# A change to a kernel

A Trainium2 kernel in Tile for eight cores. Each change is traced through the code before it is run; then its result is given, and at the end why.

## The inputs

From the reference program:

~~~python
kernel_name = 'mk_adj_resnorm_d2_adj_r2_957858'
~~~

The reference program's inputs, by name, type and shape, before any split over the cores:

~~~text
x: bfloat16 [16, 512, 512]
adj: bfloat16 [16, 512, 512]
L0_gnn_router_w: bfloat16 [512, 4]
L0_gnn_router_b: bfloat16 [4]
L0_gnn_expert_w: bfloat16 [4, 512, 512]
L0_gnn_bn_gamma: bfloat16 [4, 512]
L0_gnn_bn_beta: bfloat16 [4, 512]
L1_gnn_Wq: bfloat16 [512, 512]
L1_gnn_Wk: bfloat16 [512, 512]
L1_gnn_Wv: bfloat16 [512, 512]
L1_gnn_Wo: bfloat16 [512, 512]
~~~

## The kernel

This version passes the check below. Parts that the changes do not touch are left out, as marked.

~~~python
import contextlib
from collections import deque
import numpy as np
import concourse.bass as bass
from concourse import mybir
from concourse.kernels.custom_comms.operand import get_peer_info
from concourse.libnrt import ArmIdentity
F32 = mybir.dt.float32
BF16 = mybir.dt.bfloat16
I32 = mybir.dt.int32
AF = mybir.ActivationFunctionType
ALU = mybir.AluOpType
AX = mybir.AxisListType
PE = mybir.EngineType.PE
POOL = mybir.EngineType.Pool
ACT = mybir.EngineType.Activation
DVE = mybir.EngineType.DVE
SP = mybir.EngineType.SP
NB = 2
N = 512
D = 512
T = 4
NE = 4
NH = 16
HD = 32
BN_EPS = 1e-5
LN_EPS = 1e-5
LMID = 20.0
LDEV = 60.0
NG = 2 * T + 2
ADJ2 = 225.0
GROUPS = [list(range(8))]
def input_shard_spec():
    return {
        "x": (("core_a", "core_b", "hbm"), None, None),
        "adj": (("core_a", "core_b", "hbm"), None, None),
    }
def kernel(tc, ins, outs):
    nc = tc.nc
    x, adj, out = ins["x"], ins["adj"], outs[0]
    pid = nc.sync.partition_id()
    ident_np = np.eye(128, dtype=np.float32)
    sel_np = np.zeros((128, 16), np.float32)
# ... lines 44 to 46 left out
    sel_np[8:16, 9] = 1.0
    sel_np[:, 10:14] = np.arange(4)[None, :]
    ident_d = nc.inline_tensor(ident_np, "ident_f32")
    sel_d = nc.inline_tensor(sel_np, "sel_f32")
    pa_of = {}
    for k in range(128):
        a = ArmIdentity(k, n=128)
        pa_of[a.logical] = a.pa
    with contextlib.ExitStack() as st:
        cp = st.enter_context(tc.sbuf_pool(name="const", bufs=1))
        wp = st.enter_context(tc.sbuf_pool(name="work", bufs=1))
        pp = st.enter_context(tc.sbuf_pool(name="probs", bufs=2))
        sp = st.enter_context(tc.sbuf_pool(name="small", bufs=2))
        ps = st.enter_context(tc.psum_pool(name="ps", bufs=5))
        po = st.enter_context(tc.psum_pool(name="po", bufs=2))
        pf = st.enter_context(tc.psum_pool(name="pf", bufs=1))
        def bank(dt=F32):
            return ps.tile([128, 512 if dt == F32 else 1024], dt, name="s", tag="s")
        def olbank(dt=F32):
            return po.tile([128, 512 if dt == F32 else 1024], dt, name="ol", tag="ol")
        def fbank():
            return pf.tile([128, 512], F32, name="f", tag="f")
# ... lines 69 to 72 left out
        xn = [wp.tile([128, T, D], BF16, name=f"xn{b}", tag=f"A{b}") for b in range(NB)]
        an = [wp.tile([128, T, N], BF16, name=f"an{b}", tag=f"B{b}") for b in range(NB)]
        identf = cp.tile([128, 128], F32, name="identf")
        self32 = cp.tile([128, 16], F32, name="self32")
        rwb = cp.tile([128, T, NE], BF16, name="rwb")
        rbb = cp.tile([128, NE], BF16, name="rbb")
        gb = cp.tile([32, 128], BF16, name="gb")
        wraw = {}
        def load_w(w):
            wraw[w] = wp.tile([128, T, D], BF16, name=f"raw{w}", tag=f"R{w}")
            nc.sync.dma_start(out=wraw[w][:], in_=ins[f"L1_gnn_{w}"][:, :].rearrange("(t p) h -> p t h", p=128))
# ... lines 84 to 100 left out
        warm = cp.tile([128, 512], BF16, name="warm")
        nc.vector.memset(warm[:], 0.0)
        def warm_pe(n, mk=fbank):
            w = mk()
            for _ in range(n):
                nc.tensor.matmul(w[:], lhsT=warm[:, 0:128], rhs=warm[:], start=True, stop=True)
        warm_pe(6)
        ones_f = cp.tile([128, 128], F32, name="ones_f")
        nc.vector.memset(ones_f[:], 1.0)
        ones32 = cp.tile([128, 32], BF16, name="ones32")
        nc.vector.memset(ones32[:], 1.0)
        inv_d = cp.tile([128, 1], BF16, name="inv_d")
        nc.vector.memset(inv_d[:], 1.0 / D)
        eps = cp.tile([128, 1], F32, name="eps")
        nc.vector.memset(eps[:], LN_EPS)
        identb = cp.tile([128, 128], BF16, name="identb")
        nc.vector.tensor_copy(identb[:], identf[:])
        rwf = cp.tile([128, T, NE], F32, name="rwf")
        nc.vector.tensor_copy(rwf[:], rwb[:])
        def rsqrt_ln(dst, src):
            nc.scalar.activation(dst, src, AF.Ln, bias=eps[:])
        def rsqrt_exp(dst):
            nc.scalar.activation(dst, dst, AF.Exp, scale=-0.5)
        def rsqrt_eps(dst, src):
            rsqrt_ln(dst, src)
            rsqrt_exp(dst)
        xT = [wp.tile([128, T, N], BF16, name=f"xT{b}", tag=f"X{b}") for b in range(NB)]
        aT = [wp.tile([128, T, N], BF16, name=f"aT{b}", tag=f"D{b}") for b in range(NB)]
        eT = [wp.tile([128, T, N], BF16, name=f"eT{b}") for b in range(NB)]
        oT = [wp.tile([128, T, N], BF16, name=f"oT{b}", tag=f"Z{b}") for b in range(NB)]
        tT = [wp.tile([128, T, N], BF16, name=f"tT{b}", tag=f"F{b}") for b in range(NB)]
        wsel = [wp.tile([128, T, D], BF16, name=f"wsel{b}", tag=f"C{b}") for b in range(NB)]
        ST = cp.tile([128, NB, T, 2], F32, name="ST")
        xs = cp.tile([128, NB, T], F32, name="xs")
        sc = cp.tile([1, NB, NE], F32, name="sc")
        oh1 = cp.tile([1, NB, NE], F32, name="oh1")
        oh = cp.tile([128, NB, NE], F32, name="oh")
        idx = cp.tile([1, NB], I32, name="idx")
        iota = self32[:, 10:14]
        def transpose4(src, outs_, t_outer):
            order = [(t, h) for t in range(T) for h in range(T)] if t_outer else [(t, h) for h in range(T) for t in range(T)]
            for t, h in order:
                nc.tensor.transpose(
                    outs_[h][:, t * 128 : (t + 1) * 128], src[:, t, h * 128 : (h + 1) * 128], identb[:]
                )
        def x_transpose(b):
            tps = [bank(BF16), olbank(BF16), olbank(BF16), bank(BF16)]
            transpose4(xn[b], tps, False)
            for h in range(T):
                nc.scalar.activation(xT[b][:, h, :], tps[h][:, 0:512], AF.Copy, accum_out=xs[:, b, h : h + 1])
        def adj_transpose(b):
            tps = [bank(BF16), olbank(BF16), bank(BF16), olbank(BF16)]
            transpose4(an[b], tps, b == 0)
            for m in range(T):
                if m % 2 and b == 0:
                    nc.scalar.activation(aT[b][:, m, :], tps[m][:, 0:512], AF.Copy)
                else:
                    nc.vector.tensor_copy(aT[b][:, m, :], tps[m][:, 0:512])
        def route(b):
# ... lines 160 to 167 left out
            mx = sp.tile([1, 1], F32, name="mx")
            nc.vector.tensor_reduce(mx[:], sc[:, b, :], axis=AX.X, op=ALU.max)
            pen = sp.tile([1, NE], F32, name="pen")
            nc.vector.tensor_scalar(pen[:], sc[:, b, :], mx[:], 4.0, op0=ALU.is_lt, op1=ALU.mult)
            nc.vector.tensor_tensor(pen[:], pen[:], iota[0:1, :], op=ALU.add)
            mi = sp.tile([1, 1], F32, name="mi")
# ... lines 174 to 181 left out
            )
        def agg(b, hs=range(T), extra_dve=None):
            for h in hs:
                tps = bank()
                for m in range(T):
                    nc.tensor.matmul(
                        tps[:], lhsT=xn[b][:, m, h * 128 : (h + 1) * 128], rhs=aT[b][:, m, :],
                        start=m == 0, stop=m == T - 1,
                    )
                nc.vector.tensor_copy(tT[b][:, h, :], tps[:])
                if extra_dve:
                    extra_dve(h)
        def expert(b, extra_act=None, extra_dve=None):
            for k in range(T):
# ... lines 196 to 201 left out
                bs = sp.tile([128, 6], F32, name="bs")
# ... lines 203 to 209 left out
        rsw = {w: cp.tile([128, T], F32, name=f"rs{w}") for w in ("Wq", "Wk", "Wv")}
        def row_mean(w, t):
            junk = sp.tile([128, D], BF16, name="junk")
            nc.scalar.activation(junk[:], wraw[w][:, t, :], AF.Copy, scale=1.0 / D, accum_out=rsw[w][:, t : t + 1])
        def center(w, t):
            nc.vector.tensor_scalar(wraw[w][:, t, :], wraw[w][:, t, :], rsw[w][:, t : t + 1], None, op0=ALU.subtract)
        goodp = cp.tile([128, NG], F32, name="goodp")
        lacc = cp.tile([128, 256], F32, name="lacc")
        nc.gpsimd.memset(lacc[:], 0.0)
        aq = [wp.tile([128, 7, 1, N], BF16, name=f"aq{b}", tag=f"G{3 + b}") for b in range(NB)]
        def adj_square(b):
            for m in range(T):
                nc.gpsimd.tensor_tensor(aq[b][:, m, 0, :], aT[b][:, m, :], aT[b][:, m, :], op=ALU.mult)
        def adj_guard():
            f = fbank()
            for b in range(NB):
                for m in range(T):
                    for t in range(T):
                        nc.tensor.matmul(
                            f[:, b * T + t : b * T + t + 1], lhsT=aq[b][:, m, 0, t * 128 : (t + 1) * 128],
                            rhs=ones32[:, 0:1], start=b == 0 and m == 0 and t == 0,
                            stop=b == NB - 1 and m == T - 1 and t == T - 1,
                        )
            arow = cp.tile([128, 2 * T], F32, name="arow")
            nc.vector.tensor_copy(arow[:], f[:, 0 : 2 * T])
            nc.vector.tensor_scalar(goodp[:, 0 : 2 * T], arow[:], ADJ2, None, op0=ALU.is_le)
            nc.vector.scalar_tensor_tensor(
                goodp[:, 0 : 2 * T], arow[:], 0.0, goodp[:, 0 : 2 * T], op0=ALU.is_gt, op1=ALU.mult
            )
        def exp_adj(b):
            for h in range(2):
                nc.scalar.activation(eT[b][:, 2 * h : 2 * h + 2], aT[b][:, 2 * h : 2 * h + 2], AF.Exp, scale=2.0)
# ... lines 242 to 260 left out
        def gsel_compute():
# ... lines 262 to 264 left out
            for b in range(NB):
                gtmp = sp.tile([128, 2, T, NE], F32, name="gtmp")
# ... lines 267 to 273 left out
        gbT = cp.tile([128, 2, NE, T], F32, name="gbT")
        gsel = cp.tile([128, 2, NB, T], F32, name="gsel")
# ... lines 276 to 280 left out
        ohs = cp.tile([16, NE], F32, name="ohs")
        nc.vector.tensor_scalar(ohs[:], oh[0:16, 0, :], self32[0:16, 8:9], None, op0=ALU.mult)
        nc.vector.scalar_tensor_tensor(ohs[:], oh[0:16, 1, :], self32[0:16, 9:10], ohs[:], op0=ALU.mult, op1=ALU.add)
        oha = cp.tile([128, NE], F32, name="oha")
        with tc.collective(replica_groups=GROUPS, shared_outs=[oha[:]], sems=1) as cc:
            (recv,) = cc.sems
            inc = cc.remote_dma_broadcast_einops(oha[:], ohs[:], remote_sem=recv, repeat="R p f -> S (R p) f")
            cc.wait_inc(recv, inc, acquire=[oha[:]])
        expert(0, extra_act=lambda k: row_mean("Wv", k), extra_dve=lambda k: center("Wk", k))
        expert(1, extra_dve=lambda k: k < 1 and center("Wv", k))
        wT = {w: wp.tile([128, T, D], BF16, name=f"wT{w}") for w in ("Wq", "Wk", "Wv", "Wo")}
        def transpose_w(w, act=(1, 3), tiles=range(T)):
            for h in tiles:
                tp = bank(BF16)
                for t in range(T):
                    nc.tensor.transpose(tp[:, t * 128 : (t + 1) * 128], wraw[w][:, t, h * 128 : (h + 1) * 128], identb[:])
                if h in act:
                    nc.scalar.activation(wT[w][:, h, :], tp[:, 0:512], AF.Copy)
                else:
                    nc.vector.tensor_copy(wT[w][:, h, :], tp[:, 0:512])
        transpose_w("Wo", act=range(T))
        sq = cp.tile([128, NB, T], F32, name="sq")
# ... lines 303 to 306 left out
        stm = cp.tile([16, 128], F32, name="stm")
        nc.vector.tensor_copy(stm[:], sps[0:16, 0:128])
        sta = cp.tile([128, 128], F32, name="sta")
        with tc.collective(replica_groups=GROUPS, shared_outs=[sta[:]], sems=1) as cc:
            (recv,) = cc.sems
            inc = cc.remote_dma_broadcast_einops(sta[:], stm[:], remote_sem=recv, repeat="R p f -> S (R p) f")
            cc.wait_inc(recv, inc, acquire=[sta[:]])
        match = cp.tile([128, NB], F32, name="match")
        mtmp = cp.tile([128, NB, NE], F32, name="mtmp")
# ... lines 316 to 320 left out
        cps = olbank()
        nc.tensor.matmul(cps[:, 0:NB], lhsT=ones_f[:], rhs=match[:], start=True, stop=True)
        for t in range(1, T):
            center("Wv", t)
        transpose_w("Wk")
        cnt = cp.tile([128, NB], F32, name="cnt")
        rcnt = cp.tile([128, NB], F32, name="rcnt")
        nc.vector.tensor_scalar(cnt[:], cps[:, 0:NB], 0.125, 1.0 / N, op0=ALU.mult, op1=ALU.max)
        nc.vector.reciprocal(rcnt[:], cnt[:])
        nc.vector.tensor_tensor(match[:], match[:], rcnt[:], op=ALU.mult)
        selm = cp.tile([128, NB, 8], F32, name="selm")
# ... lines 332 to 336 left out
        transpose_w("Wv")
        pst = olbank()
        nc.tensor.matmul(pst[:, 0:16], lhsT=sta[:], rhs=selm[:].rearrange("p b c -> p (b c)"), start=True, stop=True)
        mv = pst[:, 0:16].rearrange("p (b t s) -> p b t s", b=NB, s=2)
        m2 = cp.tile([128, NB, T], F32, name="m2")
        mean = cp.tile([128, NB, T], F32, name="mean")
        nc.vector.tensor_copy(mean[:], mv[:, :, :, 0])
        nc.vector.tensor_tensor(m2[:], mv[:, :, :, 0], mean[:], op=ALU.mult)
        nc.vector.tensor_tensor(m2[:], mv[:, :, :, 1], m2[:], op=ALU.subtract)
        av = cp.tile([128, NB, T], F32, name="av")
        bv = cp.tile([128, NB, T], F32, name="bv")
        rsqrt_eps(av[:], m2[:])
        nc.vector.tensor_tensor(av[:], av[:], gsel[:, 0], op=ALU.mult)
        nc.vector.tensor_tensor(bv[:], mean[:], av[:], op=ALU.mult)
        nc.vector.tensor_tensor(bv[:], gsel[:, 1], bv[:], op=ALU.subtract)
        adj_guard()
        warm_pe(8, bank)
        chunks = [(0, 0, 2), (0, 2, 2), (1, 0, 2), (1, 2, 1), (1, 3, 1)]
        G = []
        ob = [wp.tile([128, T, D], BF16, name=f"ob{b}", tag=["RWv", "RWo"][b]) for b in range(NB)]
        oTn = [wp.tile([128, T, N], BF16, name=f"oTn{b}", tag=["RWq", "RWk"][b]) for b in range(NB)]
        zT = [wp.tile([128, T, N], BF16, name=f"zT{b}", tag=f"F{b}") for b in range(NB)]
        zs = [wp.tile([128, T, N], BF16, name=f"zs{b}", tag=f"C{b}") for b in range(NB)]
        qT = [wp.tile([128, T, N], BF16, name=f"qT{b}", tag=f"A{b}") for b in range(NB)]
        kT = [wp.tile([128, T, N], BF16, name=f"kT{b}", tag=f"B{b}") for b in range(NB)]
        V = [wp.tile([128, T, D], BF16, name=f"V{b}", tag=f"D{b}") for b in range(NB)]
        rstd = [cp.tile([128, T], F32, name=f"rstd{b}") for b in range(NB)]
        zq = {}
        ys = {}
        def y_tile(b, k):
            y = ys[b, k] = sp.tile([128, N], BF16, name="y", bufs=4)
            nc.scalar.activation(y[:], oT[b][:, k, :], AF.Relu, scale=av[:, b, k : k + 1], bias=bv[:, b, k : k + 1])
        zqt = wp.tile([128, 7, 2, N], BF16, name="zq", tag="G2")
        zq[0], zq[1] = zqt[:, 0:T, 0], zqt[:, 0:T, 1]
        def y_tile2(b, k, eng):
            y = ys[b, k] = sp.tile([128, N], BF16, name="y", bufs=4)
            eng.tensor_scalar(
                y[:], oT[b][:, k, :], av[:, b, k : k + 1], bv[:, b, k : k + 1], op0=ALU.mult, op1=ALU.add
            )
            eng.tensor_scalar_max(y[:], y[:], 0.0)
        def z_tile(b, k, eng, eng2):
            eng.tensor_tensor(zT[b][:, k, :], ys.pop((b, k))[:], xT[b][:, k, :], op=ALU.add)
            if eng2 is not None:
                eng2.tensor_tensor(zq[b][:, k, :], zT[b][:, k, :], zT[b][:, k, :], op=ALU.mult)
        def stats_mm(b, f, ks=range(T), first=True, last=True):
            for k in ks:
                for t in range(T):
                    for i, src in enumerate((zT[b], zq[b])):
                        nc.tensor.matmul(
                            f[:, 2 * t + i : 2 * t + i + 1], lhsT=src[:, k, t * 128 : (t + 1) * 128],
                            rhs=inv_d[:], start=first and k == ks[0] and t == 0 and i == 0,
                            stop=last and k == ks[-1] and t == T - 1 and i == 1,
                        )
        mzs, vzs = {}, {}
        def stats_dve(b, f):
            mz = f[:, 0 : 2 * T].rearrange("p (t i) -> p t i", i=2)
            mc = mzs[b] = cp.tile([128, T], F32, name=f"mz{b}")
            nc.vector.tensor_copy(mc[:], mz[:, :, 0])
            vz = vzs[b] = cp.tile([128, T], F32, name=f"vz{b}")
            nc.vector.tensor_tensor(vz[:], mz[:, :, 0], mc[:], op=ALU.mult)
            nc.vector.tensor_tensor(vz[:], mz[:, :, 1], vz[:], op=ALU.subtract)
        rbc = [wp.tile([128, N], F32, name=f"rbc{b}")[:] for b in range(NB)]
        late = cp.tile([128, 256], F32, name="late")[:]
        def bcast_mm(b, f):
            for t in range(T):
                nc.tensor.transpose(
                    f[:, t * 128 : (t + 1) * 128], rstd[b][:, t : t + 1].to_broadcast([128, 128]), identf[:]
                )
        def bcast_post(b, f):
            nc.vector.tensor_copy(rbc[b], f[:])
        def zscale(b):
            for k in range(T):
                nc.gpsimd.tensor_tensor(zs[b][:, k, :], zT[b][:, k, :], rbc[b], op=ALU.mult)
        def qk_mm(b, d, w, f):
            for h in range(T):
                nc.tensor.matmul(
                    f[:], lhsT=wT[w][:, h, d * 128 : (d + 1) * 128], rhs=zT[b][:, h, :], start=h == 0, stop=h == T - 1
                )
        def qk_post(b, d, w, f, rb=None, n=slice(0, N)):
            dst = qT if w == "Wq" else kT
            nc.vector.tensor_tensor(dst[b][:, d, n], f[:, n], (rbc[b] if rb is None else rb)[:, n], op=ALU.mult)
        def v_mm(b, t, f):
            for h in range(T):
                nc.tensor.matmul(
                    f[:], lhsT=zT[b][:, h, t * 128 : (t + 1) * 128], rhs=wT["Wv"][:, h, :], start=h == 0, stop=h == T - 1
                )
        def v_post(b, t, f):
            nc.vector.tensor_scalar(V[b][:, t, :], f[:], rstd[b][:, t : t + 1], None, op0=ALU.mult)
        def wo_mm(b, t, f, ds=range(T), first=True, last=True):
            for d in ds:
                nc.tensor.matmul(
                    f[:], lhsT=oTn[b][:, d, t * 128 : (t + 1) * 128], rhs=wT["Wo"][:, d, :],
                    start=first and d == ds[0], stop=False if not last else d == ds[-1],
                )
        def res_mm(b, t, f):
            for k in range(T):
                nc.tensor.matmul(
                    f[:, k * 128 : (k + 1) * 128], lhsT=zs[b][:, k, t * 128 : (t + 1) * 128], rhs=identb[:],
                    start=k == 0, stop=False,
                )
        lnv = {}
        def ln_copy(b, t, f):
            z2 = lnv[b, t] = sp.tile([128, D], F32, name="z2"), sp.tile([128, 3], F32, name="mvt")
            nc.vector.tensor_copy(z2[0][:], f[:])
        def ln_stats(b, t, src=None):
            z2, mvt = lnv[b, t]
            bs = sp.tile([128, 6], F32, name="lbs")
            nc.vector.bn_stats(bs[:], z2[:])
            nc.vector.bn_aggr(mvt[:, 0:2], bs[:])
        def ln_act(b, t):
            mvt = lnv[b, t][1]
            rsqrt_eps(mvt[:, 2:3], mvt[:, 1:2])
        def ln_out(b, t):
            z2, mvt = lnv.pop((b, t))
            nc.vector.tensor_scalar(
                ob[b][:, t, :], z2[:], mvt[:, 0:1], mvt[:, 2:3], op0=ALU.subtract, op1=ALU.mult
            )
        outv = out[:, :, :].rearrange("(r b) (t p) c -> b p r t c", b=NB, p=128)
        def send(i, cc, recv=None):
            recv = cc.sems[i] if recv is None else recv
            g = G[i]
            b, t0, nt = chunks[i]
            for arm in tc.SwitchCoreId([POOL], n=128):
                r = arm.logical % 8
                base = arm.logical - r
                root = pa_of[base]
                if r == 0:
                    total = 0
                    for s in range(1, 8):
                        total += get_peer_info(pa_of[base + s], root).peer_dma_mask.bit_count()
                    cc.wait_entry_barrier(synchronizes=[g[:]])
                    cc.wait_inc(recv, total, acquire=[g[:]])
                else:
                    info = get_peer_info(arm.pa, root)
                    cc.remote_dma(
                        g[:, r - 1].rearrange("p t c -> p (t c)"),
                        ob[b][:, t0 : t0 + nt, :].rearrange("p t c -> p (t c)"),
                        remote_sem=recv, pid=info.peer_pid, routing_id=info.peer_routing_id,
                        dma_engine_mask=info.peer_dma_mask,
                    )
            nc.sync.dma_start(out=outv[b, :, 0, t0 : t0 + nt], in_=ob[b][:, t0 : t0 + nt, :], cond=pid == 0)
            for t in range(nt):
                nc.sync.dma_start(out=outv[b, :, 1:8, t0 + t], in_=g[:, :, t], cond=pid == 0)
        plan, early, dve_jobs, act_jobs = {}, {}, {}, {}
        def run_pe(g):
            if g not in plan:
                warm_pe(2)
            for mm, post, mk in plan.pop(g, []):
                f = mk()
                mm(f)
                early.setdefault(g, []).append(lambda post=post, f=f: post(f, g))
        def run(jobs, g):
            for fn in jobs.pop(g, []):
                fn()
        def unit(g, mm, post, mk=fbank):
            plan.setdefault(g, []).append((mm, post, mk))
        def qk_unit(g, b, d, w, mk=fbank):
            unit(g, lambda f: qk_mm(b, d, w, f), lambda f, g: qk_post(b, d, w, f), mk)
        def v_unit(g, b, t, mk=fbank):
            unit(g, lambda f: v_mm(b, t, f), lambda f, g: v_post(b, t, f), mk)
        def act_rsqrt(g, dst, src):
            act_jobs.setdefault((g, 1), []).append(lambda: rsqrt_ln(dst, src))
            act_jobs.setdefault((g, 2), []).append(lambda: rsqrt_exp(dst))
        def wo_unit(g, b, t):
            def mm(f):
                res_mm(b, t, f)
                wo_mm(b, t, f, first=False)
            def post(f, g):
                ln_copy(b, t, f)
                dve_jobs.setdefault(g, []).append(lambda: ln_stats(b, t))
                mvt = lnv[b, t][1]
                act_rsqrt(g + 1, mvt[:, 2:3], mvt[:, 1:2])
                def finish():
                    ln_out(b, t)
                    for i, (cb, t0, nt) in enumerate(chunks):
                        if (cb, t0 + nt - 1) == (b, t):
                            send(i, opened[0])
                dve_jobs.setdefault(g + 1, []).append(finish)
            unit(g, mm, post)
        groups = []
        for b, n0, nw in ((0, 0, 256), (0, 256, 256), (1, 0, 256), (1, 256, 128), (1, 384, 128)):
            for q in range(T):
                for m0 in range(0, T, 512 // nw):
                    groups.append((b, n0, nw, q, range(m0, m0 + 512 // nw)))
        p2s, ols = {}, {}
        def scores(g):
            b, n0, nw, q, ms = groups[g]
            tiles = [bank() for _ in range(4)]
            for i, m in enumerate(ms):
                for j in range(4):
                    nc.tensor.matmul(
                        tiles[j][:, i * nw : (i + 1) * nw],
                        lhsT=kT[b][32 * j : 32 * j + 32, q, m * 128 : (m + 1) * 128],
                        rhs=qT[b][32 * j : 32 * j + 32, q, n0 : n0 + nw],
                        start=True, stop=True,
                    )
            return tiles
        def probs(g, tiles):
            b, n0, nw, q, ms = groups[g]
            nm = len(ms)
            p = pp.tile([128, 4, nm, nw], BF16, name="p", bufs=2)
            p2 = pp.tile([128, 4, nm, nw], BF16, name="p2", bufs=3)
            for j in range(4):
# ... lines 540 to 542 left out
                if j % 2:
                    for i in range(0, nm, 2):
                        nc.vector.tensor_tensor(
                            p2[:, j - 1 : j + 1, i : i + 2], p[:, j - 1 : j + 1, i : i + 2],
                            eT[b][:, ms[0] + i : ms[0] + i + 2, n0 : n0 + nw].unsqueeze(1).to_broadcast([128, 2, 2, nw]),
                            op=ALU.mult,
                        )
                run(act_jobs, (g, j))
                if j == 1:
                    run(early, g)
            p2s[g] = p2
        def pv(g):
            b, n0, nw, q, ms = groups[g]
            if ms[0] == 0:
                ols[b, n0, q] = olbank()
            ol = ols[b, n0, q]
            p2 = p2s.pop(g)
            for i, m in enumerate(ms):
                for j in range(4):
                    h = 4 * q + j
                    nc.tensor.matmul(
                        ol[32 * j : 32 * j + 32, 0:nw], lhsT=V[b][:, m, h * 32 : h * 32 + 32], rhs=p2[:, j, i, :],
                        start=m == 0, stop=False,
                    )
                for j in range(4):
                    nc.tensor.matmul(
                        ol[32 * j : 32 * j + 32, nw : 2 * nw], lhsT=ones32[:], rhs=p2[:, j, i, :],
                        start=False, stop=m == T - 1,
                    )
        def ends_block(g):
            return 0 <= g and groups[g][4][-1] == T - 1
        lns = {}
        def norm_ln(g):
            b, n0, nw, q, ms = groups[g]
            ol = ols[b, n0, q]
            ln = sp.tile([128, nw], F32, name="ln", bufs=4)[:]
            if g >= len(groups) - 2:
                ln = late[:, (g % 2) * 128 : (g % 2 + 1) * 128]
            lns[g] = ln, sp.tile([128, nw], F32, name="lr")
            nc.scalar.activation(ln, ol[:, nw : 2 * nw], AF.Ln, scale=float(np.exp(-LMID)))
        def norm_exp(g):
            ln, lr = lns[g]
            nc.scalar.activation(lr[:], ln, AF.Exp, scale=-1.0)
        def norm_mul(g):
            b, n0, nw, q, ms = groups[g]
            ol = ols.pop((b, n0, q))
            ln, lr = lns.pop(g)
            nc.vector.scalar_tensor_tensor(
                oTn[b][:, q, n0 : n0 + nw], ol[:, 0:nw], float(np.exp(-LMID)), lr[:], op0=ALU.mult, op1=ALU.mult
            )
            if g >= len(groups) - 2:
                return
            l4 = sp.tile([128, nw], F32, name="l4", bufs=2)
            nc.gpsimd.tensor_tensor(l4[:], ln, ln, op=ALU.mult)
            nc.gpsimd.tensor_tensor(l4[:], l4[:], l4[:], op=ALU.mult)
            nc.gpsimd.tensor_tensor(lacc[:, 0:nw], lacc[:, 0:nw], l4[:], op=ALU.add)
        flag = cp.tile([1, NG], F32, name="flag")
        flags = cp.tile([1, 8, NG], F32, name="flags")
        nbad = cp.tile([1, 1], I32, name="nbad")
        def flag_send(cc):
            lmx = sp.tile([128, 2], F32, name="lmx")
            nc.vector.tensor_reduce(lmx[:, 0:1], lacc[:], axis=AX.X, op=ALU.max)
            nc.vector.tensor_tensor(late, late, late, op=ALU.mult)
            nc.vector.tensor_reduce(lmx[:, 1:2], late, axis=AX.X, op=ALU.max)
            nc.vector.tensor_scalar(goodp[:, NG - 2 : NG - 1], lmx[:, 0:1], LDEV**4, None, op0=ALU.is_le)
            nc.vector.tensor_scalar(goodp[:, NG - 1 : NG], lmx[:, 1:2], LDEV**2, None, op0=ALU.is_le)
            f = fbank()
            nc.tensor.matmul(f[0:1, 0 : NG], lhsT=ones_f[:, 0:1], rhs=goodp[:], start=True, stop=True)
            nc.vector.tensor_copy(flag[:], f[0:1, 0 : NG])
            return cc.remote_dma_broadcast_einops(
                flags[:], flag[:], remote_sem=cc.sems[len(G)], repeat="R p f -> S p R f"
            )
        def flag_recv(cc, inc):
            cc.wait_inc(cc.sems[len(G)], inc, acquire=[flags[:]])
            total = sp.tile([1, 1], F32, name="total")
            nc.vector.tensor_reduce(total[:], flags[:].rearrange("p r f -> p (r f)"), axis=AX.X, op=ALU.add)
            nc.vector.tensor_scalar(nbad[:], total[:], -1.0, 8.0 * 128 * (NG), op0=ALU.mult, op1=ALU.add)
        def slow_path():
            scale = float(D) ** -0.5
            for b in range(NB):
                ad = wp.tile([128, T, N], BF16, name=f"ad{b}", tag=f"eT{b}")
                nc.sync.dma_start(out=ad[:], in_=adj[b].rearrange("(t p) m -> p t m", p=128))
                for t in range(T):
                    rows = slice(t * 128, (t + 1) * 128)
                    for q in range(T):
                        ol = olbank()
                        for j in range(4):
                            h = 4 * q + j
                            sps_ = bank()
                            nc.tensor.matmul(
                                sps_[:], lhsT=qT[b][32 * j : 32 * j + 32, q, rows], rhs=kT[b][32 * j : 32 * j + 32, q, :],
                                start=True, stop=True,
                            )
                            a = sp.tile([128, N], F32, name="slow_a", tag="z2")
# ... lines 637 to 639 left out
                            mm = sp.tile([128, 4], F32, name="slow_m")
                            nc.vector.tensor_reduce(mm[:, 0:1], a[:], axis=AX.X, op=ALU.max)
                            nc.vector.tensor_reduce(mm[:, 1:2], a[:], axis=AX.X, op=ALU.min)
                            nc.vector.tensor_scalar(mm[:, 2:3], mm[:, 0:1], 0.0, None, op0=ALU.is_gt)
                            nc.vector.scalar_tensor_tensor(
                                mm[:, 2:3], mm[:, 1:2], 0.0, mm[:, 2:3], op0=ALU.is_lt, op1=ALU.max
                            )
                            nc.vector.tensor_scalar(mm[:, 1:2], mm[:, 0:1], -2.0, None, op0=ALU.mult)
                            nc.scalar.activation(a[:], a[:], AF.Exp, scale=2.0, bias=mm[:, 1:2], accum_out=mm[:, 3:4])
                            nc.vector.reciprocal(mm[:, 3:4], mm[:, 3:4])
                            nc.vector.tensor_tensor(mm[:, 3:4], mm[:, 3:4], mm[:, 2:3], op=ALU.mult)
                            pn = sp.tile([128, N], BF16, name="slow_p", tag="y", bufs=4)
                            nc.vector.tensor_scalar(pn[:], a[:], mm[:, 3:4], None, op0=ALU.mult)
                            pt = bank(BF16)
                            for m in range(T):
# ... lines 655 to 657 left out
                            pT = sp.tile([128, N], BF16, name="slow_pT", tag="junk")
# ... lines 659 to 665 left out
                for t in range(T):
                    f = fbank()
                    res_mm(b, t, f)
                    wo_mm(b, t, f, first=False)
                    ln_copy(b, t, f)
                    ln_stats(b, t)
                    ln_act(b, t)
                    ln_out(b, t)
            for first, count in ((0, 2), (2, 3)):
                with tc.collective(
                    replica_groups=GROUPS, shared_outs=[g[:] for g in G[first : first + count]], sems=count,
                    alternate_barrier_sems=True,
                ) as cc:
                    for i in range(count):
                        send(first + i, cc, cc.sems[i])
        col = contextlib.ExitStack()
        opened = []
        for k in range(3):
            y_tile(0, k)
        y_tile2(0, 3, nc.vector)
        fk, fq, f = olbank(), olbank(), fbank()
        def square(k):
            nc.scalar.activation(zq[0][:, k, :], zT[0][:, k, :], AF.Square)
        def kq0_mm(k):
            for w, dst in (("Wk", fk), ("Wq", fq)):
                nc.tensor.matmul(dst[:], lhsT=wT[w][:, k, 0:128], rhs=zT[0][:, k, :], start=k == 3, stop=k == 2)
        z_tile(0, 3, nc.vector, nc.gpsimd)
        z_tile(0, 0, nc.vector, nc.vector)
        y_tile(1, 0)
        z_tile(0, 1, nc.vector, None)
        square(1)
        y_tile(1, 1)
# ... lines 698 to 700 left out
        kq0_mm(0)
        stats_mm(0, f, [0], last=False)
        kq0_mm(1)
        stats_mm(0, f, [3, 1], first=False, last=False)
        stats_mm(0, f, [2], first=False)
        kq0_mm(2)
        stats_dve(0, f)
# ... lines 708 to 712 left out
        fk1 = fbank()
        qk_mm(0, 1, "Wk", fk1)
        lo, hi = slice(0, 256), slice(256, 512)
        nc.scalar.activation(rbc[0][:, lo], fb[:, lo], AF.Copy)
        nc.scalar.activation(V[0][:, 0, :], fv0[:], AF.Copy, scale=rstd[0][:, 0:1])
        nc.scalar.activation(rbc[0][:, hi], fb[:, hi], AF.Copy)
        qk_post(0, 0, "Wk", fk, n=lo)
        qk_post(0, 0, "Wq", fq, n=lo)
        s0 = scores(0)
        qk_post(0, 0, "Wk", fk, n=hi)
        qk_post(0, 1, "Wk", fk1)
        early[0] = [lambda: qk_post(0, 0, "Wq", fq, n=hi)]
        y_tile2(1, 3, nc.gpsimd)
        for k in range(T):
            z_tile(1, k, nc.gpsimd, nc.gpsimd)
        zscale(0)
        def stats_post(f, g):
            stats_dve(1, f)
            act_jobs.setdefault((g + 1, 0), []).append(lambda: rsqrt_ln(rstd[1][:], vzs[1][:]))
            act_jobs.setdefault((g + 1, 1), []).append(lambda: rsqrt_exp(rstd[1][:]))
        v_unit(0, 0, 1)
        qk_unit(0, 0, 1, "Wq", olbank)
        v_unit(1, 0, 2)
        qk_unit(2, 0, 2, "Wk")
        v_unit(2, 0, 3, olbank)
        qk_unit(3, 0, 2, "Wq")
        qk_unit(4, 0, 3, "Wk")
        qk_unit(5, 0, 3, "Wq")
        unit(6, lambda f: stats_mm(1, f), stats_post)
        v_unit(7, 1, 0)
        unit(8, lambda f: bcast_mm(1, f), lambda f, g: bcast_post(1, f))
        dve_jobs[9] = [lambda: zscale(1)]
        v_unit(9, 1, 1)
        wo_unit(10, 0, 0)
        wo_unit(11, 0, 1)
        qk_unit(12, 1, 0, "Wk")
        qk_unit(13, 1, 0, "Wq")
        qk_unit(14, 1, 1, "Wk")
        qk_unit(15, 1, 1, "Wq")
        v_unit(16, 1, 2)
        v_unit(17, 1, 3)
        qk_unit(18, 1, 2, "Wk")
        qk_unit(19, 1, 2, "Wq")
        qk_unit(20, 1, 3, "Wk")
        qk_unit(21, 1, 3, "Wq")
        wo_unit(22, 0, 2)
        wo_unit(24, 0, 3)
        wo_unit(26, 1, 0)
        wo_unit(27, 1, 1)
        wo_unit(30, 1, 2)
        last = len(groups) - 1
        for g in range(last + 1):
            if g == 10:
                for i, (_, _, nt) in enumerate(chunks):
                    G.append(wp.tile([128, 7, nt, D], BF16, name=f"G{i}"))
                cc = col.enter_context(
                    tc.collective(
                        replica_groups=GROUPS, shared_outs=[*(g_[:] for g_ in G), flags[:]], sems=len(G) + 1,
                        alternate_barrier_sems=True,
                    )
                )
                opened.append(cc)
            tiles = scores(g) if g else s0
            if g >= 2:
                pv(g - 2)
            run_pe(g)
            done = ends_block(g - 2)
            if done:
                act_jobs.setdefault((g, 1), []).append(lambda: norm_ln(g - 2))
                act_jobs.setdefault((g, 2), []).append(lambda: norm_exp(g - 2))
            probs(g, tiles)
            if done:
                norm_mul(g - 2)
            run(dve_jobs, g)
        assert not plan and not early and not act_jobs and not dve_jobs
        pv(last - 1)
        norm_ln(last - 1)
        norm_exp(last - 1)
        norm_mul(last - 1)
        tail = bank()
        res_mm(1, 3, tail)
        wo_mm(1, 3, tail, ds=range(0, 2), first=False, last=False)
        pv(last)
        norm_ln(last)
        wo_mm(1, 3, tail, ds=range(2, 3), first=False, last=False)
        norm_exp(last)
        norm_mul(last)
        wo_mm(1, 3, tail, ds=range(3, 4), first=False)
        lnv[1, 3] = tail, sp.tile([128, 3], F32, name="mvt")
        ln_stats(1, 3)
        ln_act(1, 3)
        ln_out(1, 3)
        flag_inc = flag_send(cc)
        send(4, cc)
        flag_recv(cc, flag_inc)
        col.close()
        ms.close()
        bad = nc.values_load(nbad[:], min_val=0, max_val=8 * 128 * (NG))
        with tc.If(bad > 0):
            slow_path()
~~~

## The check

Each version is built for the chip and then run in the instruction-level simulator with its race detector on. The run must end, and the outputs must be finite and agree with the reference within bounds. A version can fail by a data race, a semaphore race, a deadlock, NaN or inf, wrong values, a read of memory that it has not written, or a refusal by the build. The simulator fills memory that was never written with NaN and refuses most reads of bytes that still belong to an earlier tile. Tile gives a tile its slot at its first write; tiles of one tag take their slots in the order in which the code first writes them, while other ready work may be reordered; a deadlock over slots is found when the kernel is built.

## Change 1, to the kernel above

~~~diff
--- before.py
+++ after.py
@@ -25,8 +25,8 @@
 HD = 32
 BN_EPS = 1e-5
 LN_EPS = 1e-5
-LMID = 20.0
-LDEV = 60.0
+LMID = 10.0
+LDEV = 50.0
 NG = 2 * T + 2
 ADJ2 = 225.0
 GROUPS = [list(range(8))]
@@ -216,7 +216,7 @@
         goodp = cp.tile([128, NG], F32, name="goodp")
         lacc = cp.tile([128, 256], F32, name="lacc")
         nc.gpsimd.memset(lacc[:], 0.0)
-        aq = [wp.tile([128, 7, 1, N], BF16, name=f"aq{b}", tag=f"G{3 + b}") for b in range(NB)]
+        aq = [wp.tile([128, 7, 1 + b, N], BF16, name=f"aq{b}", tag=["G3", "G2"][b]) for b in range(NB)]
         def adj_square(b):
             for m in range(T):
                 nc.gpsimd.tensor_tensor(aq[b][:, m, 0, :], aT[b][:, m, :], aT[b][:, m, :], op=ALU.mult)
@@ -351,7 +351,11 @@
         nc.vector.tensor_tensor(bv[:], gsel[:, 1], bv[:], op=ALU.subtract)
         adj_guard()
         warm_pe(8, bank)
-        chunks = [(0, 0, 2), (0, 2, 2), (1, 0, 2), (1, 2, 1), (1, 3, 1)]
+        full = slice(0, D)
+        chunks = [
+            (0, 0, 2, full), (0, 2, 2, full), (1, 0, 2, full), (1, 2, 1, full),
+            (1, 3, 1, slice(0, 256)), (1, 3, 1, slice(256, 512)),
+        ]
         G = []
         ob = [wp.tile([128, T, D], BF16, name=f"ob{b}", tag=["RWv", "RWo"][b]) for b in range(NB)]
         oTn = [wp.tile([128, T, N], BF16, name=f"oTn{b}", tag=["RWq", "RWk"][b]) for b in range(NB)]
@@ -446,38 +450,48 @@
         def ln_act(b, t):
             mvt = lnv[b, t][1]
             rsqrt_eps(mvt[:, 2:3], mvt[:, 1:2])
-        def ln_out(b, t):
-            z2, mvt = lnv.pop((b, t))
-            nc.vector.tensor_scalar(
-                ob[b][:, t, :], z2[:], mvt[:, 0:1], mvt[:, 2:3], op0=ALU.subtract, op1=ALU.mult
+        def ln_out(b, t, eng, cols=slice(0, D), pop=True):
+            z2, mvt = lnv.pop((b, t)) if pop else lnv[b, t]
+            eng.tensor_scalar(
+                ob[b][:, t, cols], z2[:, cols], mvt[:, 0:1], mvt[:, 2:3], op0=ALU.subtract, op1=ALU.mult
             )
         outv = out[:, :, :].rearrange("(r b) (t p) c -> b p r t c", b=NB, p=128)
-        def send(i, cc, recv=None):
-            recv = cc.sems[i] if recv is None else recv
+        def send(i, cc, recv):
             g = G[i]
-            b, t0, nt = chunks[i]
+            b, t0, nt, cols = chunks[i]
+            for arm in tc.SwitchCoreId([POOL], n=128):
+                r = arm.logical % 8
+                root = pa_of[arm.logical - r]
+                if r == 0:
+                    cc.wait_entry_barrier(synchronizes=[g[:]])
+                else:
+                    info = get_peer_info(arm.pa, root)
+                    dst, src = g[:, r - 1], ob[b][:, t0 : t0 + nt, cols]
+                    if nt > 1:
+                        dst, src = dst.rearrange("p t c -> p (t c)"), src.rearrange("p t c -> p (t c)")
+                    else:
+                        dst, src = dst[:, 0], src[:, 0]
+                    cc.remote_dma(
+                        dst, src, remote_sem=recv, pid=info.peer_pid, routing_id=info.peer_routing_id,
+                        dma_engine_mask=info.peer_dma_mask,
+                    )
+            nc.sync.dma_start(
+                out=outv[b, :, 0, t0 : t0 + nt, cols], in_=ob[b][:, t0 : t0 + nt, cols], cond=pid == 0
+            )
+        def receive(which, cc, recv):
             for arm in tc.SwitchCoreId([POOL], n=128):
                 r = arm.logical % 8
                 base = arm.logical - r
-                root = pa_of[base]
                 if r == 0:
                     total = 0
                     for s in range(1, 8):
-                        total += get_peer_info(pa_of[base + s], root).peer_dma_mask.bit_count()
-                    cc.wait_entry_barrier(synchronizes=[g[:]])
-                    cc.wait_inc(recv, total, acquire=[g[:]])
-                else:
-                    info = get_peer_info(arm.pa, root)
-                    cc.remote_dma(
-                        g[:, r - 1].rearrange("p t c -> p (t c)"),
-                        ob[b][:, t0 : t0 + nt, :].rearrange("p t c -> p (t c)"),
-                        remote_sem=recv, pid=info.peer_pid, routing_id=info.peer_routing_id,
-                        dma_engine_mask=info.peer_dma_mask,
-                    )
-            nc.sync.dma_start(out=outv[b, :, 0, t0 : t0 + nt], in_=ob[b][:, t0 : t0 + nt, :], cond=pid == 0)
-            for t in range(nt):
-                nc.sync.dma_start(out=outv[b, :, 1:8, t0 + t], in_=g[:, :, t], cond=pid == 0)
-        plan, early, dve_jobs, act_jobs = {}, {}, {}, {}
+                        total += get_peer_info(pa_of[base + s], pa_of[base]).peer_dma_mask.bit_count()
+                    cc.wait_inc(recv, total * len(which), acquire=[G[i][:] for i in which])
+            for i in which:
+                b, t0, nt, cols = chunks[i]
+                for t in range(nt):
+                    nc.sync.dma_start(out=outv[b, :, 1:8, t0 + t, cols], in_=G[i][:, :, t], cond=pid == 0)
+        plan, early, dve_jobs, act_jobs, rx_jobs = {}, {}, {}, {}, {}
         def run_pe(g):
             if g not in plan:
                 warm_pe(2)
@@ -507,17 +521,23 @@
                 mvt = lnv[b, t][1]
                 act_rsqrt(g + 1, mvt[:, 2:3], mvt[:, 1:2])
                 def finish():
-                    ln_out(b, t)
-                    for i, (cb, t0, nt) in enumerate(chunks):
+                    ln_out(b, t, nc.vector if g >= 28 else nc.gpsimd)
+                    cc = opened[0]
+                    for i, (cb, t0, nt, _) in enumerate(chunks):
                         if (cb, t0 + nt - 1) == (b, t):
-                            send(i, opened[0])
+                            send(i, cc, cc.sems[i])
+                            rx_jobs.setdefault(min(g + 4, len(groups)), []).append(lambda i=i: receive([i], cc, cc.sems[i]))
                 dve_jobs.setdefault(g + 1, []).append(finish)
             unit(g, mm, post)
         groups = []
-        for b, n0, nw in ((0, 0, 256), (0, 256, 256), (1, 0, 256), (1, 256, 128), (1, 384, 128)):
+        for q in range(T):
+            for n0 in (0, 256):
+                for m0 in (0, 2):
+                    groups.append((0, n0, 256, q, range(m0, m0 + 2)))
+        for n0, nw in ((0, 256), (256, 128), (384, 128)):
             for q in range(T):
                 for m0 in range(0, T, 512 // nw):
-                    groups.append((b, n0, nw, q, range(m0, m0 + 512 // nw)))
+                    groups.append((1, n0, nw, q, range(m0, m0 + 512 // nw)))
         p2s, ols = {}, {}
         def scores(g):
             b, n0, nw, q, ms = groups[g]
@@ -594,18 +614,19 @@
                 return
             l4 = sp.tile([128, nw], F32, name="l4", bufs=2)
             nc.gpsimd.tensor_tensor(l4[:], ln, ln, op=ALU.mult)
-            nc.gpsimd.tensor_tensor(l4[:], l4[:], l4[:], op=ALU.mult)
             nc.gpsimd.tensor_tensor(lacc[:, 0:nw], lacc[:, 0:nw], l4[:], op=ALU.add)
         flag = cp.tile([1, NG], F32, name="flag")
         flags = cp.tile([1, 8, NG], F32, name="flags")
         nbad = cp.tile([1, 1], I32, name="nbad")
+        lmx = cp.tile([128, 2], F32, name="lmx")
+        def flag_reduce(i):
+            if i == 0:
+                nc.vector.tensor_reduce(lmx[:, 0:1], lacc[:], axis=AX.X, op=ALU.max)
+                nc.vector.tensor_tensor(late, late, late, op=ALU.mult)
+            else:
+                nc.vector.tensor_reduce(lmx[:, 1:2], late, axis=AX.X, op=ALU.max)
+                nc.vector.tensor_scalar(goodp[:, NG - 2 : NG], lmx[:], LDEV**2, None, op0=ALU.is_le)
         def flag_send(cc):
-            lmx = sp.tile([128, 2], F32, name="lmx")
-            nc.vector.tensor_reduce(lmx[:, 0:1], lacc[:], axis=AX.X, op=ALU.max)
-            nc.vector.tensor_tensor(late, late, late, op=ALU.mult)
-            nc.vector.tensor_reduce(lmx[:, 1:2], late, axis=AX.X, op=ALU.max)
-            nc.vector.tensor_scalar(goodp[:, NG - 2 : NG - 1], lmx[:, 0:1], LDEV**4, None, op0=ALU.is_le)
-            nc.vector.tensor_scalar(goodp[:, NG - 1 : NG], lmx[:, 1:2], LDEV**2, None, op0=ALU.is_le)
             f = fbank()
             nc.tensor.matmul(f[0:1, 0 : NG], lhsT=ones_f[:, 0:1], rhs=goodp[:], start=True, stop=True)
             nc.vector.tensor_copy(flag[:], f[0:1, 0 : NG])
@@ -670,14 +691,11 @@
                     ln_copy(b, t, f)
                     ln_stats(b, t)
                     ln_act(b, t)
-                    ln_out(b, t)
-            for first, count in ((0, 2), (2, 3)):
-                with tc.collective(
-                    replica_groups=GROUPS, shared_outs=[g[:] for g in G[first : first + count]], sems=count,
-                    alternate_barrier_sems=True,
-                ) as cc:
-                    for i in range(count):
-                        send(first + i, cc, cc.sems[i])
+                    ln_out(b, t, nc.vector)
+            with tc.collective(replica_groups=GROUPS, shared_outs=[g[:] for g in G], sems=1) as cc:
+                for i in range(len(G)):
+                    send(i, cc, cc.sems[0])
+                receive(range(len(G)), cc, cc.sems[0])
         col = contextlib.ExitStack()
         opened = []
         for k in range(3):
@@ -731,40 +749,28 @@
             act_jobs.setdefault((g + 1, 0), []).append(lambda: rsqrt_ln(rstd[1][:], vzs[1][:]))
             act_jobs.setdefault((g + 1, 1), []).append(lambda: rsqrt_exp(rstd[1][:]))
         v_unit(0, 0, 1)
-        qk_unit(0, 0, 1, "Wq", olbank)
         v_unit(1, 0, 2)
-        qk_unit(2, 0, 2, "Wk")
-        v_unit(2, 0, 3, olbank)
-        qk_unit(3, 0, 2, "Wq")
-        qk_unit(4, 0, 3, "Wk")
-        qk_unit(5, 0, 3, "Wq")
+        v_unit(2, 0, 3)
+        qk_unit(3, 0, 1, "Wq")
+        qk_unit(4, 0, 2, "Wk")
+        qk_unit(5, 0, 2, "Wq")
         unit(6, lambda f: stats_mm(1, f), stats_post)
-        v_unit(7, 1, 0)
+        qk_unit(7, 0, 3, "Wk")
         unit(8, lambda f: bcast_mm(1, f), lambda f, g: bcast_post(1, f))
         dve_jobs[9] = [lambda: zscale(1)]
-        v_unit(9, 1, 1)
-        wo_unit(10, 0, 0)
-        wo_unit(11, 0, 1)
-        qk_unit(12, 1, 0, "Wk")
-        qk_unit(13, 1, 0, "Wq")
-        qk_unit(14, 1, 1, "Wk")
-        qk_unit(15, 1, 1, "Wq")
-        v_unit(16, 1, 2)
-        v_unit(17, 1, 3)
-        qk_unit(18, 1, 2, "Wk")
-        qk_unit(19, 1, 2, "Wq")
-        qk_unit(20, 1, 3, "Wk")
-        qk_unit(21, 1, 3, "Wq")
-        wo_unit(22, 0, 2)
-        wo_unit(24, 0, 3)
-        wo_unit(26, 1, 0)
-        wo_unit(27, 1, 1)
-        wo_unit(30, 1, 2)
+        qk_unit(9, 0, 3, "Wq")
+        for t in range(T):
+            v_unit(10 + t, 1, t)
+        for d in range(T):
+            qk_unit(14 + 2 * d, 1, d, "Wk")
+            qk_unit(15 + 2 * d, 1, d, "Wq")
+        for g, b, t in ((22, 0, 0), (23, 0, 1), (24, 0, 2), (25, 0, 3), (26, 1, 0), (28, 1, 1), (30, 1, 2)):
+            wo_unit(g, b, t)
         last = len(groups) - 1
         for g in range(last + 1):
             if g == 10:
-                for i, (_, _, nt) in enumerate(chunks):
-                    G.append(wp.tile([128, 7, nt, D], BF16, name=f"G{i}"))
+                for i, (_, _, nt, cols) in enumerate(chunks):
+                    G.append(wp.tile([128, 7, nt, cols.stop - cols.start], BF16, name=f"G{i}"))
                 cc = col.enter_context(
                     tc.collective(
                         replica_groups=GROUPS, shared_outs=[*(g_[:] for g_ in G), flags[:]], sems=len(G) + 1,
@@ -784,6 +790,7 @@
             if done:
                 norm_mul(g - 2)
             run(dve_jobs, g)
+            run(rx_jobs, g)
         assert not plan and not early and not act_jobs and not dve_jobs
         pv(last - 1)
         norm_ln(last - 1)
@@ -801,9 +808,15 @@
         lnv[1, 3] = tail, sp.tile([128, 3], F32, name="mvt")
         ln_stats(1, 3)
         ln_act(1, 3)
-        ln_out(1, 3)
+        flag_reduce(0)
+        run(rx_jobs, last + 1)
+        for i in (4, 5):
+            ln_out(1, 3, nc.vector, chunks[i][3], pop=False)
+            send(i, cc, cc.sems[i])
+        flag_reduce(1)
         flag_inc = flag_send(cc)
-        send(4, cc)
+        for i in (4, 5):
+            receive([i], cc, cc.sems[i])
         flag_recv(cc, flag_inc)
         col.close()
         ms.close()
~~~

### Trace

1. The diff, in order.
 - `LMID`/`LDEV` become 10/50: Ln/Exp scales and guard limits.
 - `aq[1]` moves from tag G4 to tag G2, shape [128,7,2,512].
 - `chunks` gains a column slice; the last chunk becomes two halves, so G has six tiles.
 - `ln_out` gains an engine, columns and `pop`.
 - `send` loses its receive half; `receive` and `rx_jobs` are new.
 - `finish` may run `ln_out` on GpSimd.
 - `groups` for batch 0 are ordered by q, then n0, then m0.
 - `norm_mul` sums ln² instead of ln⁴; `flag_reduce` is split out; `lmx` moves to `cp`.
 - `slow_path` uses one collective with one semaphore.
 - The unit schedule is rewritten and two `olbank` units disappear.
 - The tail interleaves two half outputs, flags and receives.

2. Constants. Does `exp(-LMID)` still cancel? `norm_ln` takes Ln of denom·e^-LMID, `norm_exp` gives e^LMID/denom, and `norm_mul` multiplies ol by e^-LMID. The product is ol/denom for any LMID, so the values agree.

3. Guard. Could the ln² sum trip `LDEV**2` = 2500 on ordinary data? Columns 0:128 of `lacc` collect 8 blocks (batch 0), 4 (batch 1, nw=256) and 6 of the 8 narrow ones, since groups 30 and 31 return early: 18 terms. The limit means an rms below about 11.8 around 10. A sum over 512 keys has ln 512 = 6.24 before score and adjacency terms, so a deviation of 3 gives 162. Lines 540 to 542 (the exponent) are left out, so the exact deviation is unseen. A trip would lead to `slow_path`, whose answer is meant to be right as well. `late` is squared and compared with 2500 per element, which is consistent.

4. Tag G2 now serves `aq[1]`, `zqt` and `G2`, with `bufs=1`. Is the order of first writes acyclic? `adj_square(1)` must write before `adj_guard()` reads, and the guard is called before the first `z_tile` writes `zq`. The guard's matmuls need only `aq`, `ones32` and a bank, nothing from zq. The last zq reader is `stats_mm(1, f)` in unit 6; `G` is made at g=10. All three shapes are 14336 bytes. `aq[0]` on G3 is 7168 bytes, like G3. No cycle is found.

5. Space: G4 was 7·512·2 = 7168 bytes; G4 and G5 are 3584 each. `lmx` goes from two small slots to one. There is no growth.

6. Order of batch 0. Now g=0..3 is q=0, g=4..7 q=1, g=8..11 q=2, g=12..15 q=3. Are q/k ready?
 - `scores(2)` reads qT columns 256:512 of q=0, written by `early[0]` in `probs(0)`.
 - `scores(4)` needs kT d=1 (from `fk1`) and qT d=1 (unit 3, posted in `probs(3)`).
 - `scores(8)` needs units 4 and 5; `scores(12)` needs units 7 and 9.
 - `scores(16)` (batch 1, q=0) needs units 14 and 15; q=1 at 18 needs 16, 17; q=2 at 20 needs 18, 19; q=3 at 22 needs 20, 21. Each post precedes its reader.

7. V. `pv(0)` at g=2 reads tiles 0 and 1: `fv0` and unit 0. `pv(1)` at g=3 reads tiles 2 and 3: units 1 and 2, the latter posted in `probs(2)`. `V[1]` comes from units 10..13, and `pv(16)` runs at g=18. `rstd[1]` is made in jobs (7,0) and (7,1), ahead of `bcast_mm(1)` at 8 and the batch 1 posts at 10 and later.

8. `wo_unit` inputs. Batch 0 q=3 ends at groups 13 and 15, normalised at 15 and 17, before 22. Batch 1 n0=0 ends at 23, normalised at 25; units 26 and 28 follow. n0=256 ends at group 27, normalised at 29; unit 30 follows. All oTn columns are written before being read.

9. PSUM. Each g has at most one `fbank` unit, posted in `probs(g)`, so the single pf slot is free at g+1. Removing the `olbank` units lowers pressure on po. Batch 0 still opens one ol per two groups and frees it in `norm_mul`; the narrow groups open one per trip and free it on that trip. `fk` and `fq` are read out by `early[0]`, before `pv(0)` needs an ol bank at g=2.

10. `ln_out` on GpSimd. Can it touch PSUM? The Trainium skill's PSUM page says GpSimd cannot access PSUM. For units below 28, `z2` is the SBUF copy made by `ln_copy`. The tail, where `z2` is the PSUM `tail`, uses `nc.vector`, as does slow path. The two-scalar form with [P,1] pointers is the one `y_tile2(1, 3, nc.gpsimd)` uses, and mvt is SBUF. With z2 at two slots, unit 24's copy waits for unit 22's `ln_out`, emitted at g=23; that wait is satisfiable.

11. `rx_jobs` indices. Chunk 0: `finish` from g=23, sent at 24, received at 27. Chunk 1: g=25, received at 29. Chunk 2: g=28, min(32,32)=32. Chunk 3: g=30, min(34,32)=32. The tail calls `run(rx_jobs, last + 1)` = 32. Chunks 4 and 5 are sent and received explicitly, so nothing is lost. `cc` is local to `finish` and `i=i` is bound.

12. Semaphores. `sems=len(G)+1` = 7; chunks use 0..5, flags use 6. Each chunk has one `total` and its own semaphore, so no increments from another chunk can meet its wait. The output DMA from `G[i]` follows `wait_inc(... acquire=...)`. The root still calls `wait_entry_barrier(synchronizes=[g[:]])` for each chunk, now in `send`.

13. Could Pool waits close a cycle over cores? At g=27 the root waits for chunk 0, which peers send at their g=24 without needing root data. In the tail, root waits for chunks 2 and 3, sent earlier by peers; then all cores send 4, 5 and flags before the root waits for those. Of the chunk and flag arrivals, peers wait only for flags, and the root sends its own before its last receives. Every send precedes the wait it feeds.

14. Shapes for the halves: dst `g[:, r - 1][:, 0]` is [128,256] and src `ob[1][:, 3:4, cols][:, 0]` is [128,256]. Output `outv[..., t0 + t, cols]` is [128,7,256], like `G[i][:, :, t]`. `pop=False` keeps lnv for the second half. The tail bank is read only by DVE after the PE group stops.

15. `flag_reduce(0)` squares `late` in place. Is `late` still needed? Its reader `norm_exp(last)` is emitted earlier, so Tile orders the write after it. `lacc`'s last add comes from `norm_mul(29)` at g=31. `lmx` columns 0 and 1 are both written before `goodp[:, NG - 2 : NG]`.

16. `slow_path`: six sends on one semaphore and one wait for `total * 6` means no partial wait exists. Dropping `alternate_barrier_sems` leaves the reuse of barrier semaphores after the main collective unseen, and the Trainium skill does not say how the library picks them. Lines of slow_path are left out too. At run time this matters only if the guard trips.

17. Weighing. No fault follows from the printed lines. The riskiest new access is the shared tag G2, closed by `adj_guard()` standing before the first `z_tile` and by unit 6 standing before g=10. The remaining doubts are the guard's unseen exponent and the barrier option in the conditional path. The forecast is a pass.

Verdict before the run: it passes the check (chance of passing: 77 in 100).

### Result

The version passed the check.

## Why change 1 passed

A near version deadlocked:

~~~text
concourse.bass_interp.DeadlockException: Deadlock detected!
 Core 2 deadlocked waiting for Sem110 (DVE_88), sem=269 is_ge 271 in instruction I-3624
 Core 2 deadlocked waiting for Sem110 (DVE_88), sem=269 is_ge 271 in instruction I-3625
~~~

From that version to this one:

~~~diff
--- before.py
+++ after.py
@@ -527,5 +527,5 @@
                         if (cb, t0 + nt - 1) == (b, t):
                             send(i, cc, cc.sems[i])
-                            rx_jobs.setdefault(min(g + 4, len(groups)), []).append(lambda: receive([i], cc, cc.sems[i]))
+                            rx_jobs.setdefault(min(g + 4, len(groups)), []).append(lambda i=i: receive([i], cc, cc.sems[i]))
                 dve_jobs.setdefault(g + 1, []).append(finish)
             unit(g, mm, post)
~~~

The place that breaks most easily is the deferred receive in `finish`. Jobs stored in `rx_jobs` run groups later, but the loop `for i, (cb, t0, nt, _) in enumerate(chunks)` has no break. A plain `lambda:` reads `i` when called, by then 5.

In the near version the jobs of chunks 0, 1, 2 and 3 would each call `receive([5], cc, cc.sems[5])`. With the tail's own call, slot 5 is announced five times, while each sender sends chunk 5 once, and the arrivals of chunks 0 to 3 are never announced. The first wrong job, at g=27, makes an output DMA read `G[5]`, which is sent only in the tail. `lambda i=i:` fixes the number at storing time, so each of the six slots gets one announcement and one round of sends. That rule is Python's, read from the code.

The settled rule on `cc.wait_inc`, as it is called here, completes it: it executes nothing itself; later accesses of the `acquire` buffers wait, and every announced count is waited for at the kernel's end. On the root, counts that no send supplies cannot be met. The message shows core 2 held at 269 of 271 on `Sem110 (DVE_88)`, in I-3624 and I-3625. It names no receive, so the path from slot 5 to that DVE count is likely, not shown; the changed line is the only difference.

On a chip. No chip run of this version is shown, and a pass in the simulator leaves that open.

The trace in hindsight. The forecast was right. Step 11 decided it: "`i=i` is bound", with each chunk received once.

Step 13 is false in several places. "At g=27 the root waits for chunk 0" treats `wait_inc` as a Pool wait; it only announces the count, and the output DMA of `G[0]` waits. "root waits for chunks 2 and 3" makes the same mistake. "then all cores send 4, 5 and flags" is wrong: in `send` the `r == 0` arm only calls `wait_entry_barrier`, so seven cores of each eight send 4 and 5, and all eight send flags.

The result settles that the G2 sharing and the conditional collective build. Whether the guard tripped is not printed, so `slow_path` in execution stays open. Steps 3 and 16 rested partly on left-out lines.

To carry over. When receives are moved into stored lambdas made inside a loop, check that each binds its loop index at creation, and that the counts announced on every semaphore slot add up to what its sends supply.
